# Vector engine's even-half output rewritten as a hardware loop over turns, with a per-turn bias window and per-slot completion semaphores from the Tensor engine

A Trainium2 kernel in raw Bass, reviewed for correctness before it was run.

## The reference

~~~python
import numpy as np
import jax
import jax.numpy as jnp
def _softmax(x, axis=-1):
    return jax.nn.softmax(x, axis=axis)
def _gelu(x):
    return jax.nn.gelu(x, approximate=True)
def _silu(x):
    return jax.nn.silu(x)
def _sigmoid(x):
    return jax.nn.sigmoid(x)
def _layernorm(x, axis=-1, eps=1e-05):
    m = jnp.mean(x, axis=axis, keepdims=True)
    v = jnp.var(x, axis=axis, keepdims=True)
    return (x - m) / jnp.sqrt(v + eps)
def _scatter_add(tgt, idx, src, axis=0):
    return tgt.at[idx].add(src)
def _segment_sum(src, seg, n):
    return jax.ops.segment_sum(src, seg, n)
kernel_name = 'mk_cond_resid_d2_seqx_r2_2fd003'
def setup_inputs(seed: int=0):
    np.random.seed(seed)
    _w = jnp.asarray
    def _rec_inputs():
        import jax
        import jax.numpy as jnp
        _rk = jax.random.key(seed)
        x = -7.109e-05 + 0.9999 * jax.random.normal(jax.random.fold_in(_rk, 1), (128, 128, 2048), jnp.float32)
        _lenS = 128 - jax.random.randint(jax.random.fold_in(_rk, 7), (128,), 0, max(1, 128 // 4) + 1, jnp.int32)
        _lenS2 = 128 - jax.random.randint(jax.random.fold_in(_rk, 8), (128,), 0, max(1, 128 // 4) + 1, jnp.int32)
        itok_B_0_15 = jax.random.randint(jax.random.fold_in(_rk, 11), (128,), 0, 16, jnp.int32)
        itok_B_0_31 = jax.random.randint(jax.random.fold_in(_rk, 12), (128,), 0, 32, jnp.int32)
        return (x, itok_B_0_15, itok_B_0_31)
    x, itok_B_0_15, itok_B_0_31 = _rec_inputs()
    def _L0_cond_setup():
        import jax, jax.numpy as jnp
        import numpy as np
        NUM_CONDITIONS = 16
        IN_CH = 128
        OUT_CH = 128
        B = 64
        T = 2048
        key = jax.random.key(seed)
        k_x, k_w, k_c = jax.random.split(key, 3)
        x = jax.random.normal(k_x, (B, IN_CH, T), dtype=jnp.float32)
        bound = float(np.sqrt(6.0 / IN_CH))
        weights = jax.random.uniform(k_w, (NUM_CONDITIONS, IN_CH, OUT_CH), dtype=jnp.float32, minval=-bound, maxval=bound)
        condition = jax.random.randint(k_c, (B,), 0, NUM_CONDITIONS, dtype=jnp.int64)
        return {'x': x, 'weights': weights, 'condition': condition}
    _L0_cond_all = _L0_cond_setup()
    _L0_cond_in = {k: v for k, v in _L0_cond_all.items() if k in ('weights',)}
    del _L0_cond_all
    def _L1_cond_setup():
        import jax, jax.numpy as jnp
        import numpy as np
        S, C, D = (32, 128, 128)
        B, T = (64, 2048)
        key = jax.random.key(seed)
        k_x, k_w, k_s = jax.random.split(key, 3)
        x = jax.random.normal(k_x, (B, C, T), dtype=jnp.float32)
        subjects = jax.random.randint(k_s, (B,), 0, S, dtype=jnp.int64)
        std = float(np.sqrt(2.0 / (C + D)))
        weights = jax.random.normal(k_w, (S, C, D), dtype=jnp.float32) * std * (1.0 / np.sqrt(C))
        biases = jnp.zeros((S, 1, D), dtype=jnp.float32)
        return {'x': x, 'subjects': subjects, 'weights': weights, 'biases': biases}
    _L1_cond_all = _L1_cond_setup()
    _L1_cond_in = {k: v for k, v in _L1_cond_all.items() if k in ('weights', 'biases')}
    del _L1_cond_all
    return {'x': x, 'itok_B_0_15': itok_B_0_15, 'itok_B_0_31': itok_B_0_31, 'L0_cond_weights': _L0_cond_in['weights'], 'L1_cond_weights': _L1_cond_in['weights'], 'L1_cond_biases': _L1_cond_in['biases']}
def reference(x, itok_B_0_15, itok_B_0_31, L0_cond_weights, L1_cond_weights, L1_cond_biases):
    import jax
    import jax.numpy as jnp
    def _L0_cond_ref(x, weights, condition):
        import jax, jax.numpy as jnp
        import numpy as np
        NUM_CONDITIONS = 16
        IN_CH = 128
        OUT_CH = 128
        B = 64
        T = 2048
        W = weights[condition]
        return jnp.einsum('bct,bcd->bdt', x, W)
    def _L1_cond_ref(x, subjects, weights, biases):
        import jax, jax.numpy as jnp
        import numpy as np
        S, C, D = (32, 128, 128)
        B, T = (64, 2048)
        w = weights[subjects]
        b = biases[subjects]
        out = jnp.einsum('bct,bcd->bdt', x, w)
        return out + jnp.transpose(b, (0, 2, 1))
    x = x + _L0_cond_ref(x, L0_cond_weights, itok_B_0_15)
    x = x + _L1_cond_ref(x, itok_B_0_31, L1_cond_weights, L1_cond_biases)
    return x
_drawn_inputs = setup_inputs
def setup_inputs(seed=0):
    import zlib
    import numpy as np
    out = dict(_drawn_inputs(seed))
    spreads = {'L1_cond_biases': (0.0, 0.1)}
    factors = {}
    for name, (base, spread) in spreads.items():
        noise = np.random.default_rng([zlib.crc32(name.encode()), seed]).standard_normal(out[name].shape)
        drawn = base * np.exp(spread * noise) if base else spread * noise
        out[name] = jnp.asarray(drawn.astype(out[name].dtype))
    for name, factor in factors.items():
        out[name] = (out[name] * factor).astype(out[name].dtype)
    return out
~~~

## The kernel before

This version passed the check below.

~~~python
import concourse.bass as bass
from concourse import mybir
from contextlib import ExitStack
def conditioned_residual_kernel(
    nc: bass.Bass,
    x: bass.AP,
    conds: bass.AP,
    w0T: bass.AP,
    w1: bass.AP,
    bias1: bass.AP,
    out: bass.AP,
):
    fp32 = mybir.dt.float32
    int32 = mybir.dt.int32
    ALU = mybir.AluOpType
    ACT = mybir.ActivationFunctionType
    POOL = mybir.EngineType.Pool
    B, C, T = x.shape
    S0, S1 = w0T.shape[1], w1.shape[1]
    HC = C // 2
    CHUNK = 512
    HALF = T // 2
    SLOTS = 8
    PAIRS = B // 2
    TURNS = PAIRS // SLOTS
    LOAD = 16
    x_pairs = x.rearrange("(q k) (i u) t -> q (k i) (u t)", k=2, u=2)
    out_pairs = out.rearrange("(q k) (i u) t -> q (k i) (u t)", k=2, u=2)
    AWAY, AWAYS = 4, 32
    even_rows, odd_rows = out_pairs[PAIRS - 1, 0:HC, :], out_pairs[PAIRS - 1, HC:2 * HC, :]
    high_rows = odd_rows.rearrange("(r h e) f -> h e r f", r=4, h=2)
    mid_rows = even_rows[40:64, :].rearrange("(r h e) f -> h e r f", r=4, h=2)
    low_rows = even_rows[16:32, :].rearrange("(r e) f -> e r f", r=4)
    low_more = even_rows[32:40, :].rearrange("(e j) f -> j e f", j=2)
    away_rows = out[B - 2, 0:AWAYS, :]
    def even_order(to, of):
        def rows(a, b, pattern, **sizes):
            return of[:, 0, 2 * a:2 * b].rearrange(f"p ({pattern} u) -> p u {' '.join(sorted(pattern.split()))}", u=2, **sizes)
        to = to.rearrange("p u (h e r) -> p u h e r", h=2, e=8)
        yield to[:, :, 0, 0:AWAY, :], rows(16, 32, "r e", r=4)
        yield to[:, :, 1, 0:AWAY, 0:2], rows(32, 40, "e j", j=2)
        yield to[:, :, 1, 0:AWAY, 2:4], rows(0, 8, "e j", j=2)
        yield to[:, :, :, AWAY, :], rows(8, 16, "h r", h=2)
        for h in range(2):
            yield to[:, :, h, AWAY + 1:8, :], rows(40, 64, "r h e", r=4, h=2)[:, :, :, h, :]
    ctx = ExitStack()
    with ctx:
        def sb(name, shape, dt=fp32):
            return ctx.enter_context(nc.sbuf_tensor(name, shape, dt))
        def pb(name, shape):
            return ctx.enter_context(nc.psum_tensor(name, shape, fp32))
        def sem(name):
            return ctx.enter_context(nc.semaphore(name))
        cond_sb = sb("cond_sb", [1, 2, B], int32)
        cond_rep = sb("cond_rep", [S1, B], int32)
        row = sb("row", [S1, B], int32)
        onehot = sb("onehot", [S1, B])
        w0T_sb = sb("w0T_sb", [C, S0, C])
        w1_sb = sb("w1_sb", [C, S1, C])
        bias_sb = sb("bias_sb", [C, S1])
        biasT = sb("biasT", [S1, 2, HC])
        bias_of = sb("bias_of", [C, B])
        biasT_even = sb("biasT_even", [S1, 2, HC])
        biasT_odd = sb("biasT_odd", [S1, 2, HC])
        biasT_away = sb("biasT_away", [S1, AWAYS])
        bias_last = sb("bias_last", [C, 2, 2])
        bias_away = sb("bias_away", [AWAYS, 2])
        last = sb("last", [C, 2 * T])
        spare = sb("spare", [C, T])
        aside = sb("aside", [5, 2, 32], int32)
        ident = sb("ident", [C, C])
        map0T = sb("map0T", [C, 2, 2, 2, HC])
        map1 = sb("map1", [C, 2, 2, 2, HC])
        both = sb("both", [C, 2, 2, 2, C])
        both_away = sb("both_away", [HC, 2, AWAYS])
        xt = sb("xt", [C, SLOTS, 2 * T])
        acc0 = pb("acc0", [C, T])
        acc1 = pb("acc1", [C, T])
        CB = T - CHUNK
        cond_loaded = sem("cond_loaded")
        rep_loaded = sem("rep_loaded")
        w0_loaded = sem("w0_loaded")
        w1_loaded = sem("w1_loaded")
        bias_loaded = sem("bias_loaded")
        zeroed = sem("zeroed")
        ident_ready = sem("ident_ready")
        row_ready = sem("row_ready")
        onehot_ready = sem("onehot_ready")
        turned = sem("turned")
        biasT_ready = sem("biasT_ready")
        picked = sem("picked")
        bias_ready = sem("bias_ready")
        maps_ready = [sem(f"maps_ready{s}") for s in range(SLOTS)]
        combined = sem("combined")
        both_ready = [sem(f"both_ready{s}") for s in range(SLOTS)]
        lo_done0 = sem("lo_done0")
        lo_done1 = sem("lo_done1")
        hi_done0 = sem("hi_done0")
        hi_done1 = sem("hi_done1")
        lo_out = [sem(f"lo_out{s}") for s in range(SLOTS)]
        hi_out = [sem(f"hi_out{s}") for s in range(SLOTS)]
        x_loaded = [sem(f"x_loaded{q}") for q in range(SLOTS)]
        stored = [sem(f"stored{q}") for q in range(SLOTS)]
        picked_last = sem("picked_last")
        picked_away = sem("picked_away")
        bias_last_ready = sem("bias_last_ready")
        bias_away_ready = sem("bias_away_ready")
        away_done = [sem(f"away_done{a}") for a in range(2)]
        last_stored = sem("last_stored")
        last_stored_pool = sem("last_stored_pool")
        away_out = [sem(f"away_out{a}") for a in range(2)]
        w0T_v = w0T_sb[:, :, :].rearrange("p s (i u) -> p s u i", u=2)
        w1_v = w1_sb[:, :, :].rearrange("p s (i u) -> p s u i", u=2)
        ident_v = ident[:, :].rearrange("p (i u) -> p u i", u=2)
        block = ctx.enter_context(nc.Block())
        @block.sync
        def _(sp):
            sp.dma_start(w0T_sb[:, :, :], w0T).then_inc(w0_loaded, LOAD)
            sp.dma_start(w1_sb[:, :, :], w1).then_inc(w1_loaded, LOAD)
            for q in range(PAIRS):
                slot = q % SLOTS
                if q >= SLOTS:
                    sp.wait_ge(stored[slot], LOAD * (q // SLOTS))
                sp.dma_start(xt[:, slot, :], x_pairs[q, :, :]).then_inc(x_loaded[slot], LOAD)
        @block.gpsimd
        def _(pool):
            nc.gpsimd.memset(ident[:, :], 0.0).then_inc(zeroed, 1)
            nc.gpsimd.iota(row[:, :], [[0, B]], base=0, channel_multiplier=1).then_inc(row_ready, 1)
            pool.wait_ge(zeroed, 1)
            nc.gpsimd.affine_select(out=ident[:, :], in_=ident[:, :], compare_op=ALU.not_equal, fill=1.0, base=0,
                                    pattern=[[-1, C]], channel_multiplier=1).then_inc(ident_ready, 1)
            pool.wait_ge(ident_ready, 1)
            pool.wait_ge(cond_loaded, LOAD)
            pool.wait_ge(w0_loaded, LOAD)
            pool.wait_ge(w1_loaded, LOAD)
            GROUP = 16
            for b in range(B):
                if b % GROUP == 0:
                    _, i0 = nc.values_load_multi_w_load_instructions(
                        cond_sb[0:1, 0, b:b + GROUP], engines=[POOL], min_val=0, max_val=S0 - 1,
                        skip_runtime_bounds_check_because="conditions index the maps")
                    _, i1 = nc.values_load_multi_w_load_instructions(
                        cond_sb[0:1, 1, b:b + GROUP], engines=[POOL], min_val=0, max_val=S1 - 1,
                        skip_runtime_bounds_check_because="conditions index the maps")
                q, k = b // 2, b % 2
                if q >= 2 and k == 0:
                    pool.wait_ge(combined, q - 1)
                added = nc.gpsimd.tensor_tensor(map0T[:, q % 2, :, k, :], w0T_v[:, bass.ds(i0[b % GROUP], 1), :, :], ident_v, ALU.add)
                if b == B - 1:
                    added.then_inc(maps_ready[0], 1)
                if b == B - 2:
                    for (to, of), (_, one) in zip(even_order(map1[:, 1, 0, :, :], w1_sb[:, bass.ds(i1[b % GROUP], 1), :]),
                                                  even_order(map1[:, 1, 0, :, :], ident[:, :].rearrange("p (z c) -> p z c", z=1))):
                        nc.gpsimd.tensor_tensor(to, of, one, ALU.add)
                elif b == B - 1:
                    added = nc.gpsimd.tensor_tensor(
                        map1[:, 1, 1, :, :].rearrange("p u (s r) -> p u r s", r=4),
                        w1_sb[:, bass.ds(i1[b % GROUP], 1), :].rearrange("p z (r s u) -> p z u r s", r=4, u=2),
                        ident[:, :].rearrange("p (r s u) -> p u r s", r=4, u=2), ALU.add)
                else:
                    added = nc.gpsimd.tensor_tensor(map1[:, q % 2, k, :, :], w1_v[:, bass.ds(i1[b % GROUP], 1), :, :], ident_v, ALU.add)
                if k == 1:
                    added.then_inc(maps_ready[q % SLOTS], 1)
            for h in range(2):
                nc.gpsimd.dma_start(aside[:, :, h * 16:(h + 1) * 16],
                                    row[0:5, 0:64].rearrange("p (a b) -> p a b", a=2)[:, :, 0:16]).then_inc(last_stored_pool, LOAD)
                if h == 0:
                    pool.wait_ge(hi_out[SLOTS - 1], 2 * TURNS + 2)
                at = 32 * h
                nc.gpsimd.dma_start(mid_rows[h, :, :, :],
                                    last[at + 4 * AWAY + 4:at + 32, :]).then_inc(last_stored_pool, LOAD)
                nc.gpsimd.dma_start(high_rows[h, :, :, :],
                                    last[HC + at:HC + at + 32, :]).then_inc(last_stored_pool, LOAD)
        @block.tensor
        def _(pe):
            pe.wait_ge(bias_loaded, LOAD)
            pe.wait_ge(ident_ready, 1)
            nc.tensor.matmul(acc0[0:S1, 0:C], bias_sb[:, :], ident[:, :], start=True, stop=True).then_inc(turned, 1)
            pe.wait_ge(onehot_ready, 1)
            pe.wait_ge(biasT_ready, 1)
            nc.tensor.matmul(acc1[:, 0:B], biasT[:, :, :], onehot[:, :], start=True, stop=True).then_inc(picked, 1)
            nc.tensor.matmul(acc0[:, CHUNK:CHUNK + 2], biasT_even[:, :, :], onehot[:, B - 2:B], start=True, stop=True)
            nc.tensor.matmul(acc0[:, CHUNK + 2:CHUNK + 4], biasT_odd[:, :, :], onehot[:, B - 2:B], start=True, stop=True).then_inc(picked_last, 1)
            nc.tensor.matmul(acc1[0:AWAYS, CHUNK:CHUNK + 2], biasT_away[:, :], onehot[:, B - 2:B], start=True, stop=True).then_inc(picked_away, 1)
            def combine(slot):
                for u in range(2):
                    last = nc.tensor.matmul(acc1[:, CB + u * 2 * C:CB + (u + 1) * 2 * C],
                                            map0T[:, slot % 2, u, :, :], map1[:, slot % 2, :, :, :], start=True, stop=True)
                last.then_inc(combined, 1)
            def term(acc, k, u, buf, slot, j):
                return nc.tensor.matmul(acc[:, j * CHUNK:(j + 1) * CHUNK], both[k * HC:(k + 1) * HC, buf, u, k, :],
                                        xt[k * HC:(k + 1) * HC, slot, u * T + j * CHUNK:u * T + (j + 1) * CHUNK],
                                        start=u == 0, stop=u == 1)
            def pair(slot, outs, next_count, loads):
                buf = slot % 2
                prev, next = (slot - 1) % SLOTS, (slot + 1) % SLOTS
                pe.wait_ge(x_loaded[slot], loads)
                term(acc0, 0, 0, buf, slot, 0)
                term(acc1, 1, 0, buf, slot, 0)
                term(acc0, 0, 1, buf, slot, 0)
                term(acc1, 1, 1, buf, slot, 0)
                term(acc0, 0, 0, buf, slot, 1)
                pe.wait_ge(maps_ready[next], next_count)
                term(acc1, 1, 0, buf, slot, 1)
                term(acc0, 0, 1, buf, slot, 1).then_inc(lo_done0, 1)
                term(acc1, 1, 1, buf, slot, 1).then_inc(lo_done1, 1)
                pe.wait_ge(hi_out[prev], outs)
                combine(next)
                term(acc0, 0, 0, buf, slot, 2)
                term(acc1, 1, 0, buf, slot, 2)
                term(acc0, 0, 1, buf, slot, 2)
                term(acc1, 1, 1, buf, slot, 2)
                term(acc0, 0, 0, buf, slot, 3)
                pe.wait_ge(both_ready[next], next_count)
                term(acc1, 1, 0, buf, slot, 3)
                term(acc0, 0, 1, buf, slot, 3).then_inc(hi_done0, 1)
                pe.wait_ge(lo_out[slot], outs)
                term(acc1, 1, 1, buf, slot, 3).then_inc(hi_done1, 1)
            pe.wait_ge(bias_ready, 1)
            pe.wait_ge(bias_last_ready, 1)
            pe.wait_ge(bias_away_ready, 1)
            pe.wait_ge(maps_ready[0], 1)
            combine(0)
            pe.wait_ge(both_ready[0], 1)
            with pe.Fori(1, TURNS + 1) as now:
                for s in range(SLOTS):
                    pair(s, now * 2, now + 1 if s == SLOTS - 1 else now, now * LOAD)
            pe.wait_ge(lo_out[SLOTS - 1], 2 * TURNS)
            for j in range(T // CHUNK):
                acc, at = (acc0, acc1)[j // 2], j % 2 * CHUNK
                for u in range(2):
                    away = nc.tensor.matmul(acc[0:AWAYS, at:at + CHUNK], both_away[:, u, :],
                                            xt[0:HC, SLOTS - 1, u * T + j * CHUNK:u * T + (j + 1) * CHUNK],
                                            start=u == 0, stop=u == 1)
                if j % 2 == 1:
                    away.then_inc(away_done[j // 2], 1)
        @block.vector
        def _(dve):
            dve.wait_ge(row_ready, 1)
            dve.wait_ge(rep_loaded, LOAD)
            nc.vector.tensor_tensor(onehot[:, :], cond_rep[:, :], row[:, :], ALU.is_equal).then_inc(onehot_ready, 1)
            dve.wait_ge(turned, 1)
            nc.vector.tensor_copy(biasT[:, :, :], acc0[0:S1, 0:C].rearrange("s (i u) -> s u i", u=2)).then_inc(hi_out[SLOTS - 1], 2)
            for to, of in even_order(biasT_even[:, :, :], acc0[0:S1, 0:C].rearrange("p (z c) -> p z c", z=1)):
                nc.vector.tensor_copy(to, of)
            nc.vector.tensor_copy(biasT_odd[:, :, :].rearrange("c u (s r) -> c u r s", r=4),
                                  acc0[0:S1, 0:C].rearrange("c (r s u) -> c u r s", u=2, r=4))
            nc.vector.tensor_copy(biasT_away[:, :], acc0[0:S1, 0:AWAYS]).then_inc(biasT_ready, 1)
            dve.wait_ge(picked, 1)
            nc.vector.tensor_copy(bias_of[:, :], acc1[:, 0:B]).then_inc(bias_ready, 1)
            dve.wait_ge(picked_last, 1)
            nc.vector.tensor_copy(bias_last[:, :, :], acc0[:, CHUNK:CHUNK + 4]).then_inc(bias_last_ready, 1)
            dve.wait_ge(picked_away, 1)
            nc.vector.tensor_copy(bias_away[:, :], acc1[0:AWAYS, CHUNK:CHUNK + 2]).then_inc(bias_away_ready, 1)
            dve.wait_ge(bias_ready, 1)
            def even_out(to, bias, a):
                nc.vector.tensor_scalar(to[0:HC, a:a + HALF], acc0[0:HC, a:a + HALF], bias[0:HC, :], None, ALU.add)
                return nc.vector.tensor_scalar(to[0:HC, T + a:T + a + HALF], acc0[HC:C, a:a + HALF], bias[HC:C, :], None, ALU.add)
            for q in range(PAIRS):
                to, bias = xt[:, q % SLOTS, :], bias_of[:, 2 * q:2 * q + 1]
                if q == PAIRS - 1:
                    dve.wait_ge(bias_last_ready, 1)
                    to, bias = last[:, :], bias_last[:, 0, 0:1]
                dve.wait_ge(lo_done0, q + 1)
                even_out(to, bias, 0).then_inc(lo_out[q % SLOTS], 1)
                dve.wait_ge(hi_done0, q + 1)
                even_out(to, bias, HALF).then_inc(hi_out[q % SLOTS], 1)
            dve.wait_ge(bias_away_ready, 1)
            dve.wait_ge(away_done[0], 1)
            nc.vector.tensor_scalar(spare[0:AWAYS, 0:HALF], acc0[0:AWAYS, 0:HALF], bias_away[:, 0:1], None, ALU.add).then_inc(away_out[0], 1)
        @block.scalar
        def _(act):
            act.dma_start(cond_sb[:, :, :], conds).then_inc(cond_loaded, LOAD)
            act.dma_start(bias_sb[:, :], bias1).then_inc(bias_loaded, LOAD)
            act.dma_start(cond_rep[:, :], conds[0:1, 1, :].to_broadcast([S1, B])).then_inc(rep_loaded, LOAD)
            act.wait_ge(bias_ready, 1)
            def copy_maps(q):
                act.wait_ge(combined, q + 1)
                if q == PAIRS - 1:
                    crossed = acc1[:, CB:T].rearrange("p (u k c) -> p u k c", u=2, k=2)
                    for u in range(2):
                        to = both_away[:, u, :].rearrange("p (m n u) -> p m u n", m=2, u=2)
                        of = crossed[0:HC, u, 0, :].rearrange("p (u h e r) -> p u h e r", u=2, h=2, e=8)
                        nc.scalar.activation(to[:, 0, :, :].rearrange("p u (e j) -> p u e j", j=2), of[:, :, 1, 0:AWAY, 2:4], ACT.Identity)
                        copied = nc.scalar.activation(to[:, 1, :, :].rearrange("p u (h r) -> p u h r", h=2), of[:, :, :, AWAY, :], ACT.Identity)
                    copied.then_inc(both_ready[0], 1)
                nc.scalar.activation(both[:, q % 2, :, :, :], acc1[:, CB:T], ACT.Identity).then_inc(both_ready[q % SLOTS], 1)
            def odd_out(to, bias, v, a):
                return nc.scalar.activation(to[HC:C, v * T + a:v * T + a + HALF], acc1[v * HC:(v + 1) * HC, a:a + HALF],
                                            ACT.Identity, bias=bias[v * HC:(v + 1) * HC, :])
            copy_maps(0)
            for q in range(PAIRS):
                to, bias = xt[:, q % SLOTS, :], bias_of[:, 2 * q + 1:2 * q + 2]
                if q == PAIRS - 1:
                    act.wait_ge(bias_last_ready, 1)
                    to, bias = last[:, :], bias_last[:, 1, 1:2]
                act.wait_ge(lo_done1, q + 1)
                odd_out(to, bias, 0, 0)
                if q < PAIRS - 1:
                    copy_maps(q + 1)
                odd_out(to, bias, 1, 0).then_inc(lo_out[q % SLOTS], 1)
                act.wait_ge(hi_done1, q + 1)
                odd_out(to, bias, 0, HALF)
                odd_out(to, bias, 1, HALF).then_inc(hi_out[q % SLOTS], 1)
                act.wait_ge(hi_out[q % SLOTS], 2 * (q // SLOTS + 1) + (2 if q % SLOTS == SLOTS - 1 else 0))
                if q < PAIRS - 1:
                    act.dma_start(out_pairs[q, :, :], to).then_inc(stored[q % SLOTS], LOAD)
            act.dma_start(low_rows, last[0:16, :]).then_inc(last_stored, LOAD)
            for j in range(2):
                act.dma_start(low_more[j, :, :], last[32 + j:48:4, :]).then_inc(last_stored, LOAD)
            act.wait_ge(bias_away_ready, 1)
            act.wait_ge(away_done[1], 1)
            nc.scalar.activation(spare[HC:HC + AWAYS, HALF:T], acc1[0:AWAYS, 0:HALF], ACT.Identity, bias=bias_away[:, 0:1]).then_inc(away_out[1], 1)
            for a in range(2):
                act.wait_ge(away_out[a], 1)
                act.dma_start(away_rows[:, a * HALF:(a + 1) * HALF],
                              spare[a * HC:a * HC + AWAYS, a * HALF:(a + 1) * HALF]).then_inc(last_stored, LOAD)
            for q in range(SLOTS):
                act.wait_ge(stored[q], LOAD * (TURNS if q < SLOTS - 1 else TURNS - 1))
            act.wait_ge(last_stored, 5 * LOAD)
            act.wait_ge(last_stored_pool, 6 * LOAD)
def kernel(x, itok_B_0_15, itok_B_0_31, L0_cond_weights, L1_cond_weights, L1_cond_biases):
    import numpy as _np
    import concourse.bacc as _bacc
    from concourse import mybir as _mybir
    from concourse.bass_utils import run_bass_kernel_spmd as _run
    laid_out = {
        "x": _np.asarray(x),
        "conds": _np.stack([_np.asarray(itok_B_0_15), _np.asarray(itok_B_0_31)])[None],
        "w0T": _np.asarray(L0_cond_weights).transpose(2, 0, 1),
        "w1": _np.asarray(L1_cond_weights).transpose(1, 0, 2),
        "bias1": _np.asarray(L1_cond_biases)[:, 0, :].transpose(1, 0),
    }
    nc = _bacc.Bacc("TRN2", target_bir_lowering=False, num_devices=1)
    arrays, args = {}, []
    for name, a in laid_out.items():
        a = _np.ascontiguousarray(a)
        arrays[f"in_{name}_dram"] = a
        args.append(nc.dram_tensor(f"in_{name}_dram", a.shape, _mybir.dt.from_np(a.dtype), kind="ExternalInput").ap())
    x = arrays["in_x_dram"]
    args.append(nc.dram_tensor("out_0_dram", x.shape, _mybir.dt.from_np(x.dtype), kind="ExternalOutput").ap())
    conditioned_residual_kernel(nc, *args)
    r = _run(nc, [arrays], core_ids=[0])
    return r.results[0]["out_0_dram"]
~~~

## The change

The Vector engine's 64 unrolled pair steps become a runtime loop of seven turns of eight slots, with the last turn left unrolled because its final pair writes to `last` with its own bias. Each turn first copies the turn's 16 bias columns from `bias_of` into the small fixed buffer `bias_now`, so only one instruction per turn needs a register-held offset. `lo_done0` and `hi_done0` become one semaphore per slot, so that the turn number itself is the value to wait for. This shortens the Vector engine's instruction stream and should leave the arithmetic unchanged.

~~~diff
--- before.py
+++ after.py
@@ -59,8 +59,9 @@
         w1_sb = sb("w1_sb", [C, S1, C])
         bias_sb = sb("bias_sb", [C, S1])
         biasT = sb("biasT", [S1, 2, HC])
         bias_of = sb("bias_of", [C, B])
+        bias_now = sb("bias_now", [C, 2 * SLOTS])
         biasT_even = sb("biasT_even", [S1, 2, HC])
         biasT_odd = sb("biasT_odd", [S1, 2, HC])
         biasT_away = sb("biasT_away", [S1, AWAYS])
         bias_last = sb("bias_last", [C, 2, 2])
@@ -92,11 +93,12 @@
         bias_ready = sem("bias_ready")
         maps_ready = [sem(f"maps_ready{s}") for s in range(SLOTS)]
         combined = sem("combined")
         both_ready = [sem(f"both_ready{s}") for s in range(SLOTS)]
-        lo_done0 = sem("lo_done0")
+        lo_done0 = [sem(f"lo_done0_{s}") for s in range(SLOTS)]
         lo_done1 = sem("lo_done1")
-        hi_done0 = sem("hi_done0")
+        bias_moved = sem("bias_moved")
+        hi_done0 = [sem(f"hi_done0_{s}") for s in range(SLOTS)]
         hi_done1 = sem("hi_done1")
         lo_out = [sem(f"lo_out{s}") for s in range(SLOTS)]
         hi_out = [sem(f"hi_out{s}") for s in range(SLOTS)]
         x_loaded = [sem(f"x_loaded{q}") for q in range(SLOTS)]
@@ -201,9 +203,9 @@
                 term(acc1, 1, 1, buf, slot, 0)
                 term(acc0, 0, 0, buf, slot, 1)
                 pe.wait_ge(maps_ready[next], next_count)
                 term(acc1, 1, 0, buf, slot, 1)
-                term(acc0, 0, 1, buf, slot, 1).then_inc(lo_done0, 1)
+                term(acc0, 0, 1, buf, slot, 1).then_inc(lo_done0[slot], 1)
                 term(acc1, 1, 1, buf, slot, 1).then_inc(lo_done1, 1)
                 pe.wait_ge(hi_out[prev], outs)
                 combine(next)
                 term(acc0, 0, 0, buf, slot, 2)
@@ -212,9 +214,9 @@
                 term(acc1, 1, 1, buf, slot, 2)
                 term(acc0, 0, 0, buf, slot, 3)
                 pe.wait_ge(both_ready[next], next_count)
                 term(acc1, 1, 0, buf, slot, 3)
-                term(acc0, 0, 1, buf, slot, 3).then_inc(hi_done0, 1)
+                term(acc0, 0, 1, buf, slot, 3).then_inc(hi_done0[slot], 1)
                 pe.wait_ge(lo_out[slot], outs)
                 term(acc1, 1, 1, buf, slot, 3).then_inc(hi_done1, 1)
             pe.wait_ge(bias_ready, 1)
             pe.wait_ge(bias_last_ready, 1)
@@ -255,17 +257,24 @@
             dve.wait_ge(bias_ready, 1)
             def even_out(to, bias, a):
                 nc.vector.tensor_scalar(to[0:HC, a:a + HALF], acc0[0:HC, a:a + HALF], bias[0:HC, :], None, ALU.add)
                 return nc.vector.tensor_scalar(to[0:HC, T + a:T + a + HALF], acc0[HC:C, a:a + HALF], bias[HC:C, :], None, ALU.add)
-            for q in range(PAIRS):
-                to, bias = xt[:, q % SLOTS, :], bias_of[:, 2 * q:2 * q + 1]
-                if q == PAIRS - 1:
-                    dve.wait_ge(bias_last_ready, 1)
-                    to, bias = last[:, :], bias_last[:, 0, 0:1]
-                dve.wait_ge(lo_done0, q + 1)
-                even_out(to, bias, 0).then_inc(lo_out[q % SLOTS], 1)
-                dve.wait_ge(hi_done0, q + 1)
-                even_out(to, bias, HALF).then_inc(hi_out[q % SLOTS], 1)
+            def pair(slot, now, to, bias):
+                dve.wait_ge(lo_done0[slot], now)
+                even_out(to, bias, 0).then_inc(lo_out[slot], 1)
+                dve.wait_ge(hi_done0[slot], now)
+                even_out(to, bias, HALF).then_inc(hi_out[slot], 1)
+            with dve.Fori(1, TURNS) as now:
+                dve.wait_ge(hi_out[SLOTS - 1], now * 2)
+                nc.vector.tensor_copy(bias_now[:, :], bias_of[:, bass.ds(now * (2 * SLOTS) - 2 * SLOTS, 2 * SLOTS)]).then_inc(bias_moved, 1)
+                dve.wait_ge(bias_moved, now)
+                for slot in range(SLOTS):
+                    pair(slot, now, xt[:, slot, :], bias_now[:, 2 * slot:2 * slot + 1])
+            for slot in range(SLOTS - 1):
+                q = PAIRS - SLOTS + slot
+                pair(slot, TURNS, xt[:, slot, :], bias_of[:, 2 * q:2 * q + 1])
+            dve.wait_ge(bias_last_ready, 1)
+            pair(SLOTS - 1, TURNS, last[:, :], bias_last[:, 0, 0:1])
             dve.wait_ge(bias_away_ready, 1)
             dve.wait_ge(away_done[0], 1)
             nc.vector.tensor_scalar(spare[0:AWAYS, 0:HALF], acc0[0:AWAYS, 0:HALF], bias_away[:, 0:1], None, ALU.add).then_inc(away_out[0], 1)
         @block.scalar
~~~

## The check

The check is the build for the chip, then a run in the instruction-level simulator with its race detector on. The run must end, and the outputs must be finite and agree with the reference within bounds. The ways it can end:

A. it passes
B. a data race: two accesses to the same memory (SBUF, PSUM or DRAM) that nothing orders, a PSUM bank conflict among them
C. a semaphore race: a wait that different increments can meet, or an increment or clear that is not ordered with a wait and can change what the wait sees
D. deadlock or hang: instructions wait on each other for ever, whether the build finds the cycle, the simulator stops, or the run times out
E. NaN or inf turns up in an output or on the way
F. wrong values: finite, but they differ from the reference by more than the check allows
G. a read of memory that was never written or still holds another tile's data, or an access out of bounds
H. the build refuses the kernel: no space, an operand or instruction that the hardware rules do not allow, or a check of the builder such as low-precision accumulation
I. the chip stops the program with an error

## The review, before the run

The sizes are B=128, PAIRS=64, SLOTS=8 and TURNS=8.

**Trip counts.** The PE loop `pe.Fori(1, TURNS + 1)` must run eight trips to cover 64 pairs, so the end is exclusive. `dve.Fori(1, TURNS)` therefore gives now=1..7, which is 56 pairs. The unrolled tail adds seven slots plus slot 7 into `last`, for 64 in all.

**`lo_done0[slot]` and `hi_done0[slot]`.** PE is the only engine that increments them, once per slot per turn, reaching 8. DVE waits for 1..7 in the loop and `TURNS` in the tail. PE cannot make the next turn's increment until `pe.wait_ge(lo_out[slot], outs)` and `pe.wait_ge(hi_out[prev], outs)` have seen DVE's output. Each wait is therefore met by one definite increment.

**`bias_now`, the new buffer and the place of least trust.** DVE is its only writer and only reader.
- Write then read: the copy increments `bias_moved`, and `dve.wait_ge(bias_moved, now)` precedes the first use. The count is one per trip, so it matches. The Trainium skill's VectorE page says that program order alone does not make a same-engine read after a write safe, and this wait supplies the order.
- Read then overwrite: `dve.wait_ge(hi_out[SLOTS - 1], now * 2)` guards the next copy. The `biasT` copy seeds `hi_out[7]` with 2, and each turn adds one from DVE and one from ACT. At now=1 the seed meets 2. At now=2 the value 4 needs both turn-1 increments, and at now=7 the value 14 needs six full turns.
- ACT cannot run ahead and stand in for DVE's increment. ACT's slot-7 high half in turn `now` needs `hi_done1`, which PE issues only after `lo_out[7]` reaches 2·now, and that includes DVE's share. DVE's increment rides on its last `tensor_scalar` of the turn, so the earlier reads of `bias_now` are finished.

**Deadlock.** The new wait makes DVE wait at a turn boundary for ACT's slot-7 high half of the previous turn. That half depends on `hi_done1`, `lo_out[7]`, `both_ready[0]` and `maps_ready[0]`. None of these needs DVE work from the next turn. PE may already be in slot 0's low chunks, and it waits for the same `hi_out[7]` value before its high chunks. There is no cycle.

**Indices.** The window starts at 16·now−16, which is 0..96 with 16 columns, so it ends at 112 of 128. Even a bound that counted now=8 would end at 128. `bias_now[:, 2*slot]` is `bias_of[:, 16(now-1)+2*slot]`, which equals column 2q for q=8(now−1)+slot. The tail uses q=56+slot directly, and slot 7 uses `bias_last[:, 0, 0:1]` as before.

**PSUM and `xt` reuse.** The output instructions, regions and `lo_out`/`hi_out` increments are unchanged. PE rewrites the low half of `acc0` after `lo_out[slot]` and the high half after `hi_out[prev]`. DVE still overwrites only the half of `xt` whose terms are complete. Slot 7 of the last turn goes to `last`, so the away matmuls still read intact `xt`.

**Final counts.** `hi_out[7]` ends at 2+16=18, which matches Pool's `2 * TURNS + 2`. `lo_out[7]` ends at 16, as PE expects before the away matmuls.

**Uninitialised reads.** All 16 columns of `bias_now` are written before use. `bias_of` is complete at the retained `dve.wait_ge(bias_ready, 1)`, and nothing writes it again.

**Resources.** `bias_now` costs 64 bytes per partition, on top of about 190 KiB of roughly 208 usable. Semaphores go from 76 to 91 of the 256 on the core, of which some are reserved.

**Build.** Waits on loop values already work on PE, and `bass.ds` with register values already works on Pool. What is new is a loop expression with a subtraction used as a Vector operand's offset. Its range is non-negative and in bounds, so a refusal is unlikely.

**Numerics.** An fp32 copy of the bias is exact and the adds are the same.

Chances: A 88%, B 3%, C 3%, D 2%, E 0.5%, F 1%, G 0.5%, H 1.5%, I 0.5%.

Forecast: A.

## The result

The version passed the check. It also gave the right result on a Trainium2 chip.

## An earlier try

An earlier version of this change failed with a data race:

~~~text
RaceCondition: Single-core race (core 0)
WRITE(bias_now) without proper synchronization with prior op READ(bias_now) which is DVE instruction #45, but this WRITE is only synchronized with DVE instructions through #42.
Prior Instruction I-2917 : DVE TensorScalarPtr wait:S[hi_done0_7]>=R[DVE_DVE___fori_2856_i_snap_2859] out=[dt.float32@xt_set+29696:[[32768, 64], [1, 1024]]] in=[dt.float32@acc0_set+1024:[[2048, 64], [1, 1024]], dt.float32@bias_now_set+14:[[16, 64], [1, 1]]] op0=AluOpType.add reverse0=False op1=AluOpType.bypass reverse1=False apply_transpose=False is_tensor_scalar_addr=False is_scalar_tensor_tensor=False is_tensor_tensor_scan=False negate_second_output=False 
Current Instruction I-2861 : DVE TensorCopy out=[dt.float32@bias_now_set:[[16, 128], [1, 16]]] in=[dt.float32@bias_of_set:R[DVE_tmp_2868][[128, 128], [1, 16]]]  update:S[bias_moved]++1
~~~

From that version to this one:

~~~diff
--- before.py
+++ after.py
@@ -264,6 +264,7 @@
                 dve.wait_ge(hi_done0[slot], now)
                 even_out(to, bias, HALF).then_inc(hi_out[slot], 1)
             with dve.Fori(1, TURNS) as now:
+                dve.wait_ge(hi_out[SLOTS - 1], now * 2)
                 nc.vector.tensor_copy(bias_now[:, :], bias_of[:, bass.ds(now * (2 * SLOTS) - 2 * SLOTS, 2 * SLOTS)]).then_inc(bias_moved, 1)
                 dve.wait_ge(bias_moved, now)
                 for slot in range(SLOTS):
~~~

## Why

**`bias_now` written again while slot 7 may still be reading it.** This decides the outcome. The earlier try differs only by lacking `dve.wait_ge(hi_out[SLOTS - 1], now * 2)`, and it failed with a race on `bias_now`.

The reported reader can be placed. Its output offset 29696 is 7·4096 + 1024, its PSUM offset is 1024 and its bias offset is 14. It is therefore slot 7's high half, the first of the two `tensor_scalar` instructions in `even_out`.

Numbering Vector's compute instructions from 1, waits not counted, thirteen precede the loop and the copy is #14. Eight slots of four follow, so slot 7 of trip now=1 is #43 to #46. The reader #45 fits, and the unordered write is then the copy of trip now=2.

The figure #42 fits too: it is slot 6's last output. The Tensor engine runs `pe.wait_ge(hi_out[prev], outs)` before slot 7's high chunks, so `hi_done0_7` carries knowledge of #42 and nothing later. Program order on one engine did not satisfy the detector.

**Why the added wait is enough.** `hi_out[7]` starts with 2 from the `biasT` copy and gains one from Vector and one from Scalar per turn. The wait is for 2 at now=1, which the seed meets, then 4 at now=2, and 14 at now=7, after six turns.

Scalar cannot supply Vector's share. Its slot-7 increment in turn `now` needs `hi_done1`, which follows `pe.wait_ge(lo_out[slot], outs)`. That needs Vector's own low output of the same turn, which comes after the wait in question. Vector's increment rides on #46, behind #45. Waiting for `now * 2 - 1` could be met by Scalar's increment alone and would reopen the race (not run).

**`bias_now` read after the copy.** `dve.wait_ge(bias_moved, now)` stands between them, with one increment per trip. The Tensor engine's `lo_done0[0]`, which the first reads wait for, does not order the copy. The Trainium skill's VectorE page reports stale per-partition scalars from a same-engine producer with no semaphore. Leaving this wait out was not run.

**No cycle from the new wait.** In code order, Vector finishes slot 7's high half, then waits at the top of the next trip. The holder is Scalar's slot-7 high half of the finished turn. It needs the Tensor engine's `hi_done1`, and so `lo_out[7]`, which Vector has already given, and the combined maps, which Scalar copies before that. Nothing there needs Vector's next trip, and the run ended.

**Per-slot completion counts.** `lo_done0[slot]` and `hi_done0[slot]` each gain one per turn from the Tensor engine alone. Vector waits for 1 to 7 in the loop and for 8 in the tail.

**Window and tail.** The window starts at 16·now − 16, from 0 to 96, so column `2 * slot` of `bias_now` is column 2q of `bias_of`. The tail covers q=56 to 62 directly and then `last`. A start at 16·now would give each even batch in the loop the bias of the even batch eight pairs further on: finite and wrong (not run). The register-held offset is accepted by the build: the message prints it as `R[DVE_tmp_2868]`.

**Not settled.** The earlier report names one pair of accesses, so races in later trips without the wait are inferred from the loop. Nothing shown measures speed.

## On a chip

This version gave the right result on a Trainium2 chip, but one right result does not cover every relative timing of the engines, so the ordering rests on the waits in the code and the detector's pass. Nothing shown says what the chip would do without the `hi_out` wait; the Trainium skill's VectorE page measures a same-engine read after a write, not a write after a read.

## The review in hindsight

The review was right. The deciding step was the "Read then overwrite" item: it named `dve.wait_ge(hi_out[SLOTS - 1], now * 2)` as the guard, counted the seed of 2, and worked out that "the value 4 needs both turn-1 increments". The earlier try confirms that this line is what stands between a pass and a race.

It also closed the likely objection, that Scalar's increment on the shared semaphore might stand in for Vector's, by following `hi_done1` back to `lo_out[7]`. Naming `bias_now` as the place of least trust matched where the earlier try broke.

One thing was left thin. The review said that because the increment rides on the last `tensor_scalar`, the earlier reads are finished, without giving a reason. The reported reader, #45, is exactly such an earlier read, with no increment of its own. The claim rests on Vector instructions finishing in program order. The skill's PSUM page states that the Vector queue is strict FIFO, which fits but does not spell out completion, and the pass shows the detector accepts it.

## What to carry to other kernels

When unrolled code becomes a loop that refills a small fixed buffer, check both directions on the buffer: a wait between the fill and its first read, and a wait between the last read of one trip and the fill of the next. Here one engine's program order did not satisfy the race detector for the second. Where a semaphore that already marks the end of the trip is used for this, check that its increment rides on the last read or on a later compute instruction of the same engine, count its seed, and check that no other engine's increment can make up the value.
